# A change to a kernel

A Trainium2 kernel in raw Bass. Each change is traced through the code before it is run; then its result is given, and at the end why.

## The inputs

The reference program's inputs, by name, type and shape:

~~~text
x: float32 [16, 64, 256]
ctx_2048: float32 [16, 64, 256]
L0_xattn_w_in: float32 [192, 64]
L0_xattn_b_in: float32 [192]
L0_xattn_w_out: float32 [64, 64]
L0_xattn_b_out: float32 [64]
L0_xattn_w_ct: float32 [64, 64]
L0_xattn_b_ct: float32 [64]
L0_ffn_gate_w: float32 [8, 256]
L0_ffn_w1: float32 [8, 128, 256]
L0_ffn_w2: float32 [8, 256, 128]
L0_ffn_w3: float32 [8, 128, 256]
L0_ffn_ws1: float32 [128, 256]
L0_ffn_ws2: float32 [256, 128]
L0_ffn_ws3: float32 [128, 256]
~~~

## The kernel

This version passes the check below. Parts that the changes do not touch are left out, as marked.

~~~python
from contextlib import ExitStack
import concourse.bass as bass
from concourse import mybir
F32 = mybir.dt.float32
BF16 = mybir.dt.bfloat16
U32 = mybir.dt.uint32
ALU = mybir.AluOpType
ACT = mybir.ActivationFunctionType
P = 128
B, C, T = 16, 64, 256
PAIRS = B * C // P
HALVES = 4 * PAIRS
H, D = 8, 8
HG = 4
BAND = 64
W = P + BAND
NE, INTER = 8, 128
PARTS = 3
# ... lines 19 to 21 left out
NEG = -3.0e38
SLOTS = 5
LOADS = 3
TURNS = 2 * PARTS - 1
# ... lines 26 to 35 left out
    def wait(self, n=None, wait_ge=None):
        (wait_ge or type(self.eng).wait_ge)(self.eng, self.sem, self.base + (n or self.n))
# ... lines 38 to 45 left out
def build(nc, x, ctx_in, w_qkT, b_qk, w_vT, b_v, w_oT, b_o, w_ct, b_ct, gate_wT, w1T, w3T, w2T, ws1T, ws3T, ws2T, out):
    with ExitStack() as st:
# ... lines 48 to 54 left out
        st_ps = ps("st_ps", [P, 2, 512])
        h_ps = ps("h_ps", [P, 512])
        y_ps = ps("y_ps", [P, 512])
        pv_ps = ps("pv_ps", [P, 512])
        m_ps = ps("m_ps", [P, 512])
        q_dram = nc.dram_tensor("q_parts", (2, PARTS, D * H, T), BF16, kind="Internal").ap()
        k_dram = nc.dram_tensor("k_parts", (2, TURNS, D * H, T), BF16, kind="Internal").ap()
        wqk = sb("wqk", [P, 2, P])
        bqk = sb("bqk", [P, 2])
        wv = sb("wv", [P, P])
        bv = sb("bv", [P, 2, P])
        wo = sb("wo", [P, 2, C])
        wct = sb("wct", [P, P])
        bct = sb("bct", [P, 1])
        gw = sb("gw", [P, 2, NE])
# ... lines 70 to 72 left out
        ident = sb("ident", [P, P])
        identb = sb("identb", [P, P], BF16)
        band = sb("band", [P, 2, W])
        iota8 = sb("iota8", [P, NE])
        mhalf = sb("mhalf", [P, 1])
        zrows = sb("zrows", [PARTS, HG * T], BF16)
        xin = sb("xin", [P, T])
        xn = sb("xn", [P, T])
        stat1, mv1, ve1, nm1, rs1 = sb("stat1", [P, 6]), sb("mv1", [P, 2]), sb("ve1", [P, 1]), sb("nm1", [P, 1]), sb("rs1", [P, 1])
        parts = sb("parts", [P, 2, TURNS, T], BF16)
        rest = sb("rest", [P, 2, T])
        qs = sb("qs", [P, 4, HG, T], BF16)
# ... lines 85 to 87 left out
        mparts = sb("mparts", [P, 2, PARTS, 2 * HG], BF16)
        mrest = sb("mrest", [P, 2 * HG])
        mt = sb("mt", [PARTS * 2 * HG, 2, P], BF16)
        pt = sb("pt", [P, 2, 2, HG, W])
        v = sb("v", [P, 2, 2, H, 32])
        vnext = sb("vnext", [P, 2, P])
        o1 = sb("o1", [P, 16, 32])
        rden = sb("rden", [P, 16])
        o2 = sb("o2", [P, 16, 32])
        oT = sb("oT", [P, 2, 2 * T])
        ctx = sb("ctx", [P, T])
        xres = sb("xres", [P, T])
        y = sb("y", [P, T])
        x2 = sb("x2", [P, T])
        x2k = sb("x2k", [P, T])
        stat2, mv2, ve2, nm2, rs2 = sb("stat2", [P, 6]), sb("mv2", [P, 2]), sb("ve2", [P, 1]), sb("nm2", [P, 1]), sb("rs2", [P, 1])
        xn2 = sb("xn2", [P, T])
        xn2T = sb("xn2T", [P, 2, P])
        gT = sb("gT", [NE, P])
        gtop, gdif, gexp, gsum, grec = (sb("gtop", [P, 8]), sb("gdif", [P, NE]), sb("gexp", [P, NE]),
                                        sb("gsum", [P, 1]), sb("grec", [P, 1]))
        prob, ptop, pidx, pidf = sb("prob", [P, NE]), sb("ptop", [P, 8]), sb("pidx", [P, 8], U32), sb("pidf", [P, 2])
        pick, comb, combT, crow, cb = (sb("pick", [P, 2, NE]), sb("comb", [P, NE]), sb("combT", [NE, P]),
                                       sb("crow", [1, NE * P]), sb("cb", [P, NE * P]))
        th, u, g = sb("th", [P, 2 * P]), sb("u", [P, 2 * P]), sb("g", [P, 2, 2 * P])
        gwt = sb("gwt", [P, 2, 2, P])
        res = sb("res", [P, T])
# ... lines 115 to 121 left out
        S = {n: sem(n) for n in NAMES}
        loaded = [sem(f"loaded{j}") for j in range(4)]
        def hold(eng, sem, value):
            eng.wait_ge(sem, value).then_inc(S["held_" + HELD[eng.engine]], 1)
        def wait(eng, s, r, value, alone=False):
            i, low = r
            if value(low) > 0:
                (hold if alone or eng.engine == mybir.EngineType.SP else type(eng).wait_ge)(eng, S[s] if isinstance(s, str) else s, value(i))
        def run(eng, body, link=None, per=0):
# ... lines 131 to 140 left out
        def has_half(k):
            return 0 <= k < HALVES
        def has_pair(p):
            return 0 <= p < PAIRS
        block = st.enter_context(nc.Block())
        @block.sync
        def _(sp):
# ... lines 148 to 159 left out
            def stacks(i, low, off):
                slot = off % 4
                b, hh = slot // 2, slot % 2
# ... lines 163 to 212 left out
        def _(act):
# ... lines 214 to 225 left out
            act.dma_start(w2[:, 0:NE, :], w2T).then_inc(S["w_ffn_in"], 16)
            act.dma_start(w2[:, NE, :], ws2T).then_inc(S["w_ffn_in"], 16)
            def exp(r, j, n):
                i, low = r
                kt, g0 = n // 2, 2 * (n % 2)
                wait(act, "st_done", r, lambda i: 4 * (4 * i + j) + n + 1)
                if n == 0:
                    wait(act, "pv_done", r, lambda i: 4 * i + j - 1)
                act.activation(pt[:, j % 2, kt, g0:g0 + 2, :], st_ps[:, n % 2, 0:2 * W].rearrange("p (h w) -> p h w", h=2),
                               ACT.Exp, scale=float(D) ** -0.5).then_inc(S["exp_done"], 1)
# ... lines 236 to 244 stand in the diff
                wait(act, "hidden_ready", r, lambda i: SLOTS * (i + o) + s)
# ... lines 246 to 266 stand in the diff
                        act.copy(v[:, :, :, :, 0:D].rearrange("p a b h d -> p (a b h) d"),
                                 vnext[:, :, :].rearrange("p a (h d) -> p (a h) d", d=D)).then_inc(S["v_ready"], 1)
                    if j == 0 and tail:
                        tanh(r, -2, 3)
                    if j == 1 and tail:
                        tanh(r, -2, 4)
                    if j == 2 and mid:
# ... lines 274 to 279 stand in the diff
                    if j == 3 and mid:
# ... lines 281 to 296 stand in the diff
                    if j == 2 and mid:
                        wait(act, "x2_ready", r, lambda i: i)
                        wait(act, "res_ready", r, lambda i: i - 1)
                        act.copy(x2k[:, :], x2[:, :]).then_inc(S["x2k_ready"], 1)
            run(act, body)
        @block.gpsimd
        def _(pool):
# ... lines 304 to 323 left out
            def normalize(r, p, n, src, ve, nm, rs, dst, used):
# ... lines 325 to 328 left out
                pool.tensor_scalar(dst[:, :], src[:, :], nm[:, 0:1], rs[:, 0:1], ALU.add,
                                   ALU.mult).then_inc(S["xn_ready" if n == 1 else "xn2_ready"], 1)
            def band_cut(r, j, kt):
                wait(pool, "exp_done", r, lambda i: 4 * (4 * i + j) + 2 * kt + 2, alone=True)
                edge = BAND * (1 + kt)
                low_side = pt[:, j % 2, kt, :, 0:edge]
                high_side = pt[:, j % 2, kt, :, edge:W]
                pool.affine_select(out=low_side, in_=low_side, compare_op=ALU.is_ge, fill=0.0,
                                   base=BAND - BAND * kt, pattern=[[0, HG], [1, edge]],
                                   channel_multiplier=-1).then_inc(S["band_done"], 1)
# ... lines 339 to 350 stand in the diff
                pool.tensor_tensor(gwt[:, s % 2, :, :].rearrange("p e t -> p (e t)"), g[:, s % 2, :],
                                   cb[:, e0 * P:(e0 + 2) * P], ALU.mult).then_inc(S["gated_ready"], 1)
            def body(r):
                i, low = r
                mid, tail = has_pair(low - 1), has_pair(low - 2)
                for j in range(4):
                    here = has_half(4 * low + j)
# ... lines 358 to 384 stand in the diff
            link = Link(dve, S["dve_link"])
            dve.memset(wqk[:, :, :], 0.0).then_inc(S["zeros_ready"], 1)
            dve.memset(wv[:, :], 0.0).then_inc(S["zeros_ready"], 1)
            dve.memset(wo[:, :, :], 0.0).then_inc(S["zeros_ready"], 1)
            dve.memset(wct[:, :], 0.0).then_inc(S["zeros_ready"], 1)
            dve.memset(zrows[:, :].bitcast(U32), 0).then_inc(S["zeros_ready"], 1)
            def norm_stats(src, stat, mv, ve, nm, ready):
                link(dve.bn_stats(stat[:, :], src[:, :]))
                link.wait(wait_ge=hold)
                link(dve.bn_aggr(mv[:, :], stat[:, :]))
                link.wait()
                dve.tensor_scalar(nm[:, :], mv[:, 0:1], -1.0, None, ALU.mult)
                dve.tensor_scalar(ve[:, :], mv[:, 1:2], EPS, None, ALU.add).then_inc(S[ready], 1)
            def row_max(r, j, n):
                qt = n // 2
                wait(dve, "s_done", r, lambda i: 4 * (4 * i + j + 2) + n + 1, alone=True)
                for hd in range(2):
                    col = 2 * (2 * (n % 2) + hd) + qt
                    ins = dve.tensor_tensor_reduce(masked[:, 2 * n + hd, :], s_ps[:, n % 2, W * hd:W * hd + W], band[:, qt, :], 1.0, NEG,
                                                   ALU.add, ALU.max, mx[:, j % 2, col:col + 1])
                ins.then_inc(S["max_done"], 1)
            def max_head(r, j):
                wait(dve, "mt_done", r, lambda i: 4 * i + j + 1)
# ... lines 408 to 423 stand in the diff
                dve.transpose(o1[:, :, :].rearrange("p a b -> p (a b)"), pv_ps[:, :]).then_inc(S["pv_read"], 1)
            def divide_recip(r, b, p):
                wait(dve, "pv_read", r, lambda i: 2 * (i + p) + b + 1)
                link(dve.reciprocal(rden[:, :], o1[:, :, D]))
            def divide_back(r, b, p):
                link(dve.tensor_tensor(o2[:, :, 0:D], o1[:, :, 0:D], rden[:, :].unsqueeze(2).to_broadcast([P, 16, D]), ALU.mult))
                link.wait()
                wait(dve, "o_done", r, lambda i: i + p)
                dve.transpose(oT[:, b, :], o2[:, :, :].rearrange("p a b -> p (a b)")).then_inc(S["oT_ready"], 1)
            def hidden(r, o, s):
                n = len(experts_of(s)) * P
                wait(dve, "tanh_done", r, lambda i: SLOTS * (i + o) + s + 1)
                link(dve.scalar_tensor_tensor(out=u[:, 0:n], in0=th[:, 0:n], scalar=1.0, in1=h_ps[:, 0:n],
                                              op0=ALU.add, op1=ALU.mult))
                link.wait()
                if s == 0:
                    wait(dve, "down_done", r, lambda i: SLOTS * (i + o))
                    dst = gwt[:, 0, 0, :]
                else:
                    wait(dve, "gated_ready", r, lambda i: 4 * (i + o) + max(s - 2, 0))
# ... lines 444 to 569 stand in the diff
            def scores(r, j, n):
                slot, qt, g0 = (j + 2) % 4, n // 2, 2 * (n % 2)
                if n == 0:
                    wait(pe, loaded[slot], r, lambda i: 16 * LOADS * (i + (j + 2) // 4 + 1))
                wait(pe, "max_done", r, lambda i: 4 * (4 * i + j + 2) + n - 1)
                for hd in range(2):
                    ins = pe.matmul(s_ps[:, n % 2, W * hd:W * hd + W], qs[:, slot, g0 + hd, P * qt:P * qt + P],
                                    ks[:, slot, g0 + hd, BAND * qt:BAND * qt + W], start=True, stop=True)
                ins.then_inc(S["s_done"], 1)
            def scores_t(r, j, n):
                kt, g0 = n // 2, 2 * (n % 2)
# ... lines 581 to 596 stand in the diff
                b, hh = slot // 2, slot % 2
                wait(pe, "band_done", r, lambda i: 4 * (4 * i + j - 1) + 2 * kt + 2)
                if kt == 0:
                    wait(pe, "v_ready", r, lambda i: i + (j + 3) // 4)
                    if hh == 0:
                        wait(pe, "pv_read", r, lambda i: (4 * i + j - 1) // 2 if isinstance(i, int) else 2 * i + (j - 1) // 2)
                for gq in range(HG):
                    ins = pe.matmul(pv_ps[32 * gq:32 * gq + 32, T * hh + BAND * kt:T * hh + BAND * kt + W],
                                    v[:, kt, b, HG * hh + gq, :], pt[:, (j - 1) % 2, kt, gq, :],
                                    start=(kt == 0), stop=(kt == 1), skip_group_check=True)
                if kt == 1:
                    ins.then_inc(S["pv_done"], 1)
            def up(r, o, s):
# ... lines 610 to 615 left out
                for t, w in enumerate((w1, w3)):
                    for n, e in enumerate(es):
                        c0 = (2 * t + n) * P
                        for c in range(2):
                            ins = pe.matmul(h_ps[:, c0:c0 + P], w[:, c, e * INTER:(e + 1) * INTER], xn2T[:, c, :],
                                            start=(c == 0), stop=(c == 1))
                ins.then_inc(S["up_done"], 1)
            def down(r, o, s):
                es = experts_of(s)
                if s == 0:
                    wait(pe, "hidden_ready", r, lambda i: SLOTS * (i + o) + 1)
                    wait(pe, "res_ready", r, lambda i: i + o)
                else:
                    wait(pe, "gated_ready", r, lambda i: 4 * (i + o) + s)
                for n, e in enumerate(es):
# ... lines 631 to 748 stand in the diff
_IN = ["x", "ctx_in", "w_qkT", "b_qk", "w_vT", "b_v", "w_oT", "b_o", "w_ct", "b_ct", "gate_wT", "w1T", "w3T", "w2T",
       "ws1T", "ws3T", "ws2T"]
def kernel(x, ctx_2048, L0_xattn_w_in, L0_xattn_b_in, L0_xattn_w_out, L0_xattn_b_out, L0_xattn_w_ct, L0_xattn_b_ct,
           L0_ffn_gate_w, L0_ffn_w1, L0_ffn_w2, L0_ffn_w3, L0_ffn_ws1, L0_ffn_ws2, L0_ffn_ws3):
    import numpy as np
# ... lines 754 to 759 left out
    ins = {
# ... lines 761 to 781 left out
~~~

## The check

Each version is built for the chip and then run in the instruction-level simulator with its race detector on. The run must end, and the outputs must be finite and agree with the reference within bounds. A version can fail by a data race, a semaphore race, a deadlock, NaN or inf, wrong values, a read of memory that it has not written, or a refusal by the build. The simulator fills memory that was never written with NaN and refuses most reads of bytes that still belong to an earlier tile.

## Change 1, to the kernel above

~~~diff
--- before.py
+++ after.py
@@ -236,9 +236,9 @@
             def max_rows(r, j):
                 wait(act, "mt_done", r, lambda i: 4 * i + j + 2)
                 if has_half(4 * r[1] + j):
-                    wait(act, "st_done", r, lambda i: 4 * (4 * i + j) + 2)
+                    wait(act, "st_done", r, lambda i: 4 * (4 * i + j) + 1)
                 wait(act, "row_in", r, lambda i: 16 * (4 * i + j))
-                act.copy(mt[:, (j + 1) % 2, :], st_ps[0:PARTS * 2 * HG, 1, 2 * W:]).then_inc(S["mt_ready"], 1)
+                act.copy(mt[:, (j + 1) % 2, :], st_ps[0:PARTS * 2 * HG, 0, 2 * W:]).then_inc(S["mt_ready"], 1)
             def tanh(r, o, s):
                 n = len(experts_of(s)) * P
                 wait(act, "up_done", r, lambda i: SLOTS * (i + o) + s + 1)
@@ -246,21 +246,28 @@
                 act.activation(th[:, 0:n], h_ps[:, 0:n], ACT.Tanh, scale=0.5).then_inc(S["tanh_done"], 1)
             def body(r):
                 i, low = r
-                mid, tail = has_pair(low - 1), has_pair(low - 2)
+                mid, tail, new = has_pair(low - 1), has_pair(low - 2), has_pair(low + 1)
                 for j in range(4):
                     here = has_half(4 * low + j)
+                    if has_half(4 * low + j + 1):
+                        max_rows(r, j)
                     if here:
                         exp(r, j, 0)
-                    if j == 0 and has_pair(low + 1):
+                    if j == 3 and mid:
+                        wait(act, "gdif_ready", r, lambda i: i)
+                        act.activation(gexp[:, :], gdif[:, :], ACT.Exp, accum_out=gsum[:, :]).then_inc(S["gexp_ready"], 1)
+                        tanh(r, -1, 1)
+                    if j == 0 and new:
                         wait(act, "qk_done", r, lambda i: i + 2)
                         wait(act, "parts_out", r, lambda i: 16 * 4 * (i + 1))
                         for t in range(2):
                             act.activation(parts[:, t, 0, :], m_ps[:, T * t:T * t + T], ACT.Identity,
                                            bias=bqk[:, t:t + 1]).then_inc(S["part1_ready"], 1)
-                    if has_half(4 * low + j + 1):
-                        max_rows(r, j)
                     if here:
                         exp(r, j, 1)
+                    if j == 0 and new:
+                        wait(act, "rest_ready", r, lambda i: i + 2)
+                        act.copy(parts[:, :, 1, :], rest[:, :, :]).then_inc(S["part2_ready"], 1)
                     if j == 0 and has_pair(low):
                         wait(act, "vnext_ready", r, lambda i: i + 1)
                         wait(act, "pv_done", r, lambda i: 4 * i)
@@ -274,6 +281,9 @@
                         wait(act, "xt_done", r, lambda i: i)
                         wait(act, "up_done", r, lambda i: SLOTS * (i - 1))
                         act.copy(xn2T[:, :, :].rearrange("p c t -> p (c t)"), m_ps[:, 0:2 * P]).then_inc(S["xt_ready"], 1)
+                    if here:
+                        exp(r, j, 2)
+                    if j == 2 and mid:
                         wait(act, "gt_done", r, lambda i: i)
                         act.copy(gT[:, :], m_ps[0:NE, 0:P]).then_inc(S["gt_ready"], 1)
                         tanh(r, -1, 0)
@@ -281,16 +291,6 @@
                         wait(act, "combt_done", r, lambda i: i)
                         wait(act, "crow_in", r, lambda i: 16 * (i - 1))
                         act.copy(combT[:, :], m_ps[0:NE, 0:P]).then_inc(S["combt_ready"], 1)
-                        tanh(r, -1, 1)
-                    if here:
-                        exp(r, j, 2)
-                    if j == 0 and has_pair(low + 1):
-                        wait(act, "rest_ready", r, lambda i: i + 2)
-                        act.copy(parts[:, :, 1, :], rest[:, :, :]).then_inc(S["part2_ready"], 1)
-                    if j == 2 and mid:
-                        wait(act, "gdif_ready", r, lambda i: i)
-                        act.activation(gexp[:, :], gdif[:, :], ACT.Exp, accum_out=gsum[:, :]).then_inc(S["gexp_ready"], 1)
-                    if j == 3 and mid:
                         tanh(r, -1, 2)
                     if here:
                         exp(r, j, 3)
@@ -339,12 +339,13 @@
                 pool.affine_select(out=high_side, in_=high_side, compare_op=ALU.is_ge, fill=0.0,
                                    base=BAND + BAND * kt - edge, pattern=[[0, HG], [-1, W - edge]],
                                    channel_multiplier=1).then_inc(S["band_done"], 1)
+            def spread(r, o):
+                wait(pool, "gated_ready", r, lambda i: 4 * (i + o))
+                wait(pool, "crow_in", r, lambda i: 16 * (i + o + 1), alone=True)
+                pool.partition_broadcast(cb[:, :], crow[:, :], P).then_inc(S["cb_ready"], 1)
             def weigh(r, o, s):
                 e0 = experts_of(s)[0]
                 if s == 1:
-                    wait(pool, "gated_ready", r, lambda i: 4 * (i + o))
-                    wait(pool, "crow_in", r, lambda i: 16 * (i + o + 1), alone=True)
-                    pool.partition_broadcast(cb[:, :], crow[:, :], P).then_inc(S["cb_ready"], 1)
                     wait(pool, "cb_ready", r, lambda i: i + o + 1)
                 wait(pool, "hidden_ready", r, lambda i: SLOTS * (i + o) + s + 1)
                 wait(pool, "down_done", r, lambda i: SLOTS * (i + o) + s - 1)
@@ -358,27 +359,29 @@
                     if j == 0 and low == -1:
                         normalize(r, 1, 1, xin, ve1, nm1, rs1, xn, "v_done")
                         constants()
+                    if j == 0 and tail:
+                        weigh(r, -2, 1)
+                    if j == 1 and tail:
+                        weigh(r, -2, 3)
                     if here:
                         band_cut(r, j, 0)
-                    if j == 1 and tail:
-                        weigh(r, -2, 4)
-                    if here:
-                        band_cut(r, j, 1)
                     if j == 0 and has_pair(low + 1):
                         wait(pool, "parts_out", r, lambda i: 16 * 4 * (i + 1))
                         wait(pool, "part2_ready", r, lambda i: i + 2)
                         pool.tensor_tensor(parts[:, :, 2, :], rest[:, :, :], parts[:, :, 1, :],
                                            ALU.subtract).then_inc(S["parts_ready"], 1)
                     if j == 0 and tail:
-                        weigh(r, -2, 3)
+                        weigh(r, -2, 2)
                     if j == 1 and mid:
                         normalize(r, -1, 2, x2, ve2, nm2, rs2, xn2, "xt_done")
-                    if j == 3 and mid:
-                        weigh(r, -1, 1)
+                    if j == 1 and tail:
+                        weigh(r, -2, 4)
                     if j == 3 and has_pair(low + 2):
                         normalize(r, 2, 1, xin, ve1, nm1, rs1, xn, "v_done")
-                    if j == 3 and mid:
-                        weigh(r, -1, 2)
+                    if here:
+                        band_cut(r, j, 1)
+                    if j == 3 and mid:
+                        spread(r, -1)
             run(pool, body)
         @block.vector
         def _(dve):
@@ -408,16 +411,16 @@
                 wait(dve, "max_done", r, lambda i: 4 * (4 * i + j + 3))
                 dve.tensor_copy(mparts[:, j % 2, 0, :], mx[:, j % 2, :]).then_inc(S["head_ready"], 1)
             def max_part(r, j, step):
-                q = (j + 1) % 2
+                q = j % 2
                 if step == 0:
-                    wait(dve, "mparts_ready", r, lambda i: 4 * i + j + 1)
-                    wait(dve, "head_ready", r, lambda i: 4 * i + j + 2)
+                    wait(dve, "mparts_ready", r, lambda i: 4 * i + j + 2)
+                    wait(dve, "head_ready", r, lambda i: 4 * i + j + 3)
                     dve.tensor_tensor(mrest[:, :], mx[:, q, :], mparts[:, q, 0, :], ALU.subtract).then_inc(S["mrest_ready"], 1)
                 if step == 1:
-                    wait(dve, "mrest_ready", r, lambda i: 4 * i + j + 2)
+                    wait(dve, "mrest_ready", r, lambda i: 4 * i + j + 3)
                     dve.tensor_copy(mparts[:, q, 1, :], mrest[:, :]).then_inc(S["mid_ready"], 1)
                 if step == 2:
-                    wait(dve, "mid_ready", r, lambda i: 4 * i + j + 2)
+                    wait(dve, "mid_ready", r, lambda i: 4 * i + j + 3)
                     dve.tensor_tensor(mparts[:, q, 2, :], mrest[:, :], mparts[:, q, 1, :], ALU.subtract).then_inc(S["mparts_ready"], 1)
             def divide_turn(r, b, p):
                 wait(dve, "pv_done", r, lambda i: 4 * (i + p) + 2 * b + 2)
@@ -444,126 +447,144 @@
                     dst = g[:, s % 2, 0:n]
                 dve.scalar_tensor_tensor(out=dst, in0=u[:, 0:n], scalar=0.5, in1=h_ps[:, 2 * P:2 * P + n],
                                          op0=ALU.mult, op1=ALU.mult).then_inc(S["hidden_ready"], 1)
+            def first_rest(r):
+                wait(dve, "part1_ready", r, lambda i: 2 * (i + 2))
+                wait(dve, "parts_ready", r, lambda i: i + 1)
+                for t in range(2):
+                    ins = dve.scalar_tensor_tensor(out=rest[:, t, :], in0=m_ps[:, T * t:T * t + T],
+                                                   scalar=bqk[:, t:t + 1], in1=parts[:, t, 0, :],
+                                                   op0=ALU.add, op1=ALU.subtract)
+                ins.then_inc(S["rest_ready"], 1)
+            def part_copies(r):
+                wait(dve, "part2_ready", r, lambda i: i + 2)
+                wait(dve, "parts_out", r, lambda i: 16 * 4 * (i + 1))
+                dve.tensor_copy(parts[:, 1, PARTS:TURNS, :], parts[:, 1, 0:TURNS - PARTS, :]).then_inc(S["dup_ready"], 1)
+            def next_v(r):
+                if r[1] == -1:
+                    dve.wait_ge(S["w_v_in"], 16 * 6)
+                wait(dve, "v_done", r, lambda i: i + 2)
+                wait(dve, "v_ready", r, lambda i: i + 1)
+                dve.tensor_tensor(vnext[:, :, :].rearrange("p a d -> p (a d)"), m_ps[:, 0:2 * P],
+                                  bv[:, :, :].rearrange("p a d -> p (a d)"), ALU.add).then_inc(S["vnext_ready"], 1)
+            def gate(r):
+                wait(dve, "ctx_in", r, lambda i: 32 * i)
+                wait(dve, "ct_done", r, lambda i: i - 1)
+                wait(dve, "o_done", r, lambda i: i)
+                dve.scalar_tensor_tensor(out=y[:, :], in0=m_ps[:, 0:T], scalar=0.0, in1=ctx[:, :],
+                                         op0=ALU.max, op1=ALU.mult).then_inc(S["y_ready"], 1)
+            def residual(r):
+                if r[1] == 1:
+                    dve.wait_ge(S["w_ct_in"], 16 * 4)
+                wait(dve, "x2k_ready", r, lambda i: i - 1)
+                wait(dve, "xn2_ready", r, lambda i: i - 1)
+                wait(dve, "ct_done", r, lambda i: i)
+                dve.scalar_tensor_tensor(out=x2[:, :], in0=m_ps[:, 0:T], scalar=bct[:, 0:1], in1=xres[:, :],
+                                         op0=ALU.add, op1=ALU.add).then_inc(S["x2_ready"], 1)
+                wait(dve, "x2_ready", r, lambda i: i)
+                norm_stats(x2, stat2, mv2, ve2, nm2, "ve2_ready")
+            def result(r):
+                wait(dve, "x2k_ready", r, lambda i: i - 1)
+                wait(dve, "out_done", r, lambda i: 16 * (i - 2))
+                wait(dve, "down_done", r, lambda i: SLOTS * (i - 1))
+                dve.tensor_tensor(res[:, :], y_ps[:, 0:T], x2k[:, :], ALU.add).then_inc(S["res_ready"], 1)
             def body(r):
                 i, low = r
-                mid, tail = has_pair(low - 1), has_pair(low - 2)
+                mid, tail, new = has_pair(low - 1), has_pair(low - 2), has_pair(low + 1)
                 for j in range(4):
-                    ahead, rows = has_half(4 * low + j + 2), has_half(4 * low + j + 1)
+                    ahead = has_half(4 * low + j + 2)
                     b, p = {0: (1, -1), 3: (0, 0)}.get(j, (0, -99))
                     ends = has_pair(low + p)
-                    if rows:
-                        max_part(r, j, 0)
                     if ahead:
                         row_max(r, j, 0)
-                    if j == 0:
-                        if low == -1:
-                            dve.wait_ge(S["x_in"], 16)
-                            norm_stats(xin, stat1, mv1, ve1, nm1, "ve1_ready")
-                            dve.memset(qs[:, :, :, :].rearrange("p a b c -> p (a b c)").bitcast(U32), 0).then_inc(S["zeros_ready"], 1)
-                            dve.memset(v[:, :, :, :, :], 1.0).then_inc(S["consts_ready"], 1)
-                            dve.memset(o2[:, :, :], 1.0).then_inc(S["consts_ready"], 1)
-                            for e in range(NE):
-                                dve.memset(iota8[:, e:e + 1], float(e)).then_inc(S["consts_ready"], 1)
-                            dve.wait_ge(S["consts_ready"], 2 + NE)
-                            dve.wait_ge(S["ident_ready"], 2)
-                            dve.wait_ge(S["w_qk_in"], 16 * 8)
-                    if rows:
-                        max_part(r, j, 1)
+                    if j == 0 and low == -1:
+                        dve.wait_ge(S["x_in"], 16)
+                        norm_stats(xin, stat1, mv1, ve1, nm1, "ve1_ready")
+                        dve.memset(qs[:, :, :, :].rearrange("p a b c -> p (a b c)").bitcast(U32), 0).then_inc(S["zeros_ready"], 1)
+                        dve.memset(v[:, :, :, :, :], 1.0).then_inc(S["consts_ready"], 1)
+                        dve.memset(o2[:, :, :], 1.0).then_inc(S["consts_ready"], 1)
+                        for e in range(NE):
+                            dve.memset(iota8[:, e:e + 1], float(e)).then_inc(S["consts_ready"], 1)
+                        dve.wait_ge(S["consts_ready"], 2 + NE)
+                        dve.wait_ge(S["ident_ready"], 2)
+                        dve.wait_ge(S["w_qk_in"], 16 * 8)
+                    if j == 0 and new:
+                        first_rest(r)
+                    if j == 3 and mid:
+                        wait(dve, "gexp_ready", r, lambda i: i)
+                        link(dve.reciprocal(grec[:, :], gsum[:, :]))
                     if ends:
                         divide_turn(r, b, p)
-                    if j == 2 and tail:
-                        wait(dve, "x2k_ready", r, lambda i: i - 1)
-                        wait(dve, "out_done", r, lambda i: 16 * (i - 2))
-                        wait(dve, "down_done", r, lambda i: SLOTS * (i - 1))
-                        dve.tensor_tensor(res[:, :], y_ps[:, 0:T], x2k[:, :], ALU.add).then_inc(S["res_ready"], 1)
-                    if rows:
-                        max_part(r, j, 2)
-                    if j == 0 and has_pair(low + 1):
-                        wait(dve, "part1_ready", r, lambda i: 2 * (i + 2))
-                        wait(dve, "parts_ready", r, lambda i: i + 1)
-                        for t in range(2):
-                            ins = dve.scalar_tensor_tensor(out=rest[:, t, :], in0=m_ps[:, T * t:T * t + T],
-                                                           scalar=bqk[:, t:t + 1], in1=parts[:, t, 0, :],
-                                                           op0=ALU.add, op1=ALU.subtract)
-                        ins.then_inc(S["rest_ready"], 1)
+                    if j == 3 and mid:
+                        link.wait()
+                        link(dve.tensor_scalar(prob[:, :], gexp[:, :], grec[:, 0:1], None, ALU.mult))
+                        prob_at = link.n
+                    if ahead:
+                        row_max(r, j, 1)
+                    if j == 3 and mid:
+                        link.wait(prob_at, wait_ge=hold)
+                        link(dve.max(ptop[:, :], prob[:, :]))
+                        top_at = link.n
                     if ends:
                         divide_recip(r, b, p)
                         turned = link.n
+                    if j == 1 and mid:
+                        gate(r)
+                    if j == 2 and tail:
+                        result(r)
+                    if j == 3 and mid:
+                        link.wait(top_at, wait_ge=hold)
+                        link(dve.max_index(pidx[:, :], ptop[:, :], prob[:, :]))
+                        index_at = link.n
                     if ahead:
-                        row_max(r, j, 1)
-                    if ends:
-                        link.wait(turned)
-                        divide_back(r, b, p)
-                    if j == 0 and tail:
-                        hidden(r, -2, 3)
-                    if j == 1 and mid:
-                        wait(dve, "ctx_in", r, lambda i: 32 * i)
-                        wait(dve, "ct_done", r, lambda i: i - 1)
-                        wait(dve, "o_done", r, lambda i: i)
-                        dve.scalar_tensor_tensor(out=y[:, :], in0=m_ps[:, 0:T], scalar=0.0, in1=ctx[:, :],
-                                                 op0=ALU.max, op1=ALU.mult).then_inc(S["y_ready"], 1)
-                    if j == 1 and tail:
-                        hidden(r, -2, 4)
-                    if j == 1 and mid:
-                        if low == 1:
-                            dve.wait_ge(S["w_ct_in"], 16 * 4)
-                        wait(dve, "x2k_ready", r, lambda i: i - 1)
-                        wait(dve, "xn2_ready", r, lambda i: i - 1)
-                        wait(dve, "ct_done", r, lambda i: i)
-                        dve.scalar_tensor_tensor(out=x2[:, :], in0=m_ps[:, 0:T], scalar=bct[:, 0:1], in1=xres[:, :],
-                                                 op0=ALU.add, op1=ALU.add).then_inc(S["x2_ready"], 1)
-                        wait(dve, "x2_ready", r, lambda i: i)
-                        norm_stats(x2, stat2, mv2, ve2, nm2, "ve2_ready")
-                    if j == 2 and mid:
-                        wait(dve, "g_done", r, lambda i: i, alone=True)
-                        link(dve.max(gtop[:, :], m_ps[:, 0:NE]))
-                        turned = link.n
-                        hidden(r, -1, 0)
-                        link.wait(turned)
-                        dve.tensor_scalar(gdif[:, :], m_ps[:, 0:NE], gtop[:, 0:1], None,
-                                          ALU.subtract).then_inc(S["gdif_ready"], 1)
+                        row_max(r, j, 2)
+                    if j == 3 and mid:
+                        link.wait(index_at)
+                        link(dve.tensor_copy(pidf[:, :], pidx[:, 0:2]))
+                        float_at = link.n
                     if j == 3 and has_pair(low + 2):
                         wait(dve, "x_in", r, lambda i: 16 * (i + 3))
                         norm_stats(xin, stat1, mv1, ve1, nm1, "ve1_ready")
                     if j == 3 and mid:
-                        hidden(r, -1, 1)
-                    if ahead:
-                        row_max(r, j, 2)
-                    if j == 0 and has_pair(low + 1):
-                        wait(dve, "part2_ready", r, lambda i: i + 2)
-                        wait(dve, "parts_out", r, lambda i: 16 * 4 * (i + 1))
-                        dve.tensor_copy(parts[:, 1, PARTS:TURNS, :], parts[:, 1, 0:TURNS - PARTS, :]).then_inc(S["dup_ready"], 1)
-                        if low == -1:
-                            dve.wait_ge(S["w_v_in"], 16 * 6)
-                        wait(dve, "v_done", r, lambda i: i + 2)
-                        wait(dve, "v_ready", r, lambda i: i + 1)
-                        dve.tensor_tensor(vnext[:, :, :].rearrange("p a d -> p (a d)"), m_ps[:, 0:2 * P],
-                                          bv[:, :, :].rearrange("p a d -> p (a d)"), ALU.add).then_inc(S["vnext_ready"], 1)
-                    if j == 3 and mid:
-                        hidden(r, -1, 2)
-                    if j == 2 and mid:
-                        wait(dve, "gexp_ready", r, lambda i: i)
-                        link(dve.reciprocal(grec[:, :], gsum[:, :]))
-                        link.wait()
-                        link(dve.tensor_scalar(prob[:, :], gexp[:, :], grec[:, 0:1], None, ALU.mult))
-                        link.wait(wait_ge=hold)
-                        link(dve.max(ptop[:, :], prob[:, :]))
-                        turned = link.n
-                    if ahead:
-                        row_max(r, j, 3)
-                        max_head(r, j)
-                    if j == 2 and mid:
-                        link.wait(turned, wait_ge=hold)
-                        link(dve.max_index(pidx[:, :], ptop[:, :], prob[:, :]))
-                        link.wait()
-                        link(dve.tensor_copy(pidf[:, :], pidx[:, 0:2]))
-                        link.wait()
+                        link.wait(float_at)
                         for n in range(2):
                             link(dve.tensor_scalar(pick[:, n, :], iota8[:, :], pidf[:, n:n + 1], ptop[:, n:n + 1],
                                                    ALU.is_equal, ALU.mult))
                         link.wait()
                         wait(dve, "combt_done", r, lambda i: i - 1)
                         dve.tensor_tensor(comb[:, :], pick[:, 0, :], pick[:, 1, :], ALU.add).then_inc(S["comb_ready"], 1)
+                        hidden(r, -1, 1)
+                    if j == 1 and mid:
+                        residual(r)
+                    if ahead:
+                        row_max(r, j, 3)
+                        max_head(r, j)
+                    if ends:
+                        link.wait(turned)
+                        divide_back(r, b, p)
+                    if j == 0 and tail:
+                        hidden(r, -2, 3)
+                    if j == 1 and tail:
+                        hidden(r, -2, 4)
+                    if ahead:
+                        max_part(r, j, 0)
+                    if j == 0 and new:
+                        part_copies(r)
+                    if j == 2 and mid:
+                        hidden(r, -1, 0)
+                    if ahead:
+                        max_part(r, j, 1)
+                    if j == 0 and new:
+                        next_v(r)
+                    if j == 2 and mid:
+                        wait(dve, "g_done", r, lambda i: i, alone=True)
+                        link(dve.max(gtop[:, :], m_ps[:, 0:NE]))
+                        link.wait()
+                        dve.tensor_scalar(gdif[:, :], m_ps[:, 0:NE], gtop[:, 0:1], None,
+                                          ALU.subtract).then_inc(S["gdif_ready"], 1)
+                    if j == 3 and mid:
+                        hidden(r, -1, 2)
+                    if ahead:
+                        max_part(r, j, 2)
             run(dve, body, link, DVE_LINKS)
         @block.tensor
         def _(pe):
@@ -581,16 +602,17 @@
                 if n == 0:
                     wait(pe, "row_in", r, lambda i: 16 * (4 * i + j + 1))
                 wait(pe, "exp_done", r, lambda i: 4 * (4 * i + j) + n - 1)
-                if n == 3 and has_half(4 * r[1] + j + 1):
+                if n == 2 and has_half(4 * r[1] + j + 1):
                     wait(pe, "mt_ready", r, lambda i: 4 * i + j + 2)
                 for hd in range(2):
                     ins = pe.matmul(st_ps[:, n % 2, W * hd:W * hd + W], ks[:, j, g0 + hd, P * kt:P * kt + P],
                                     qs[:, j, g0 + hd, BAND * kt:BAND * kt + W], start=True, stop=True)
                 ins.then_inc(S["st_done"], 1)
             def turn_max(r, j):
-                wait(pe, "exp_done", r, lambda i: 4 * (4 * i + j))
+                wait(pe, "exp_done", r, lambda i: 4 * (4 * i + j) - 1)
+                wait(pe, "mt_ready", r, lambda i: 4 * i + j + 1)
                 wait(pe, "mparts_ready", r, lambda i: 4 * i + j + 2)
-                pe.matmul(st_ps[0:PARTS * 2 * HG, 1, 2 * W:], mparts[:, (j + 1) % 2, :, :].rearrange("p a b -> p (a b)"), identb[:, :],
+                pe.matmul(st_ps[0:PARTS * 2 * HG, 0, 2 * W:], mparts[:, (j + 1) % 2, :, :].rearrange("p a b -> p (a b)"), identb[:, :],
                           start=True, stop=True).then_inc(S["mt_done"], 1)
             def probs_v(r, j, kt):
                 slot = (j - 1) % 4
@@ -631,118 +653,142 @@
                     ins = pe.matmul(y_ps[:, 0:T], gwt[:, s % 2, n, :], w2[:, e, :],
                                     start=(s == 0), stop=(s == SLOTS - 1 and n == 1))
                 ins.then_inc(S["down_done"], 1)
+            def qk(r):
+                wait(pe, "combt_ready", r, lambda i: i - 1)
+                if r[1] == -1:
+                    pe.wait_ge(S["w_qk_in"], 16 * 8)
+                wait(pe, "xn_ready", r, lambda i: i + 2)
+                for t in range(2):
+                    ins = pe.matmul(m_ps[:, T * t:T * t + T], wqk[:, t, :], xn[:, :], start=True, stop=True)
+                ins.then_inc(S["qk_done"], 1)
+            def project_v(r):
+                wait(pe, "part1_ready", r, lambda i: 2 * (i + 2))
+                wait(pe, "rest_ready", r, lambda i: i + 2)
+                if r[1] == -1:
+                    pe.wait_ge(S["w_v_in"], 16 * 6)
+                for kt in range(2):
+                    ins = pe.matmul(m_ps[:, P * kt:P * kt + P], xn[:, P * kt:P * kt + P], wv[:, :], start=True, stop=True)
+                ins.then_inc(S["v_done"], 1)
+            def project_o(r):
+                wait(pe, "vnext_ready", r, lambda i: min(i + 2, PAIRS) if isinstance(i, int) else i + 2)
+                if r[1] == 1:
+                    pe.wait_ge(S["w_o_in"], 16 * 9)
+                wait(pe, "oT_ready", r, lambda i: 2 * i)
+                for b in range(2):
+                    for hh in range(2):
+                        ins = pe.matmul(m_ps[C * b:C * b + C, 0:T], wo[:, hh, :], oT[:, b, T * hh:T * hh + T],
+                                        start=(hh == 0), stop=(hh == 1))
+                ins.then_inc(S["o_done"], 1)
+            def project_ct(r):
+                if r[1] == 1:
+                    pe.wait_ge(S["w_ct_in"], 16 * 4)
+                wait(pe, "y_ready", r, lambda i: i)
+                pe.matmul(m_ps[:, 0:T], wct[:, :], y[:, :], start=True, stop=True).then_inc(S["ct_done"], 1)
+            def turn_x(r):
+                wait(pe, "x2_ready", r, lambda i: i)
+                wait(pe, "xn2_ready", r, lambda i: i)
+                for c in range(2):
+                    ins = pe.transpose(m_ps[:, P * c:P * c + P], xn2[:, P * c:P * c + P], ident[:, :])
+                ins.then_inc(S["xt_done"], 1)
+            def logits(r):
+                if r[1] == 1:
+                    pe.wait_ge(S["w_gate_in"], 16)
+                wait(pe, "xt_ready", r, lambda i: i)
+                for c in range(2):
+                    ins = pe.matmul(m_ps[0:NE, 0:P], gw[:, c, :], xn2T[:, c, :], start=(c == 0), stop=(c == 1))
+                ins.then_inc(S["gt_done"], 1)
+            def turn_logits(r):
+                wait(pe, "gt_ready", r, lambda i: i, alone=True)
+                pe.transpose(m_ps[:, 0:NE], gT[:, :], ident[0:NE, 0:NE]).then_inc(S["g_done"], 1)
+            def turn_comb(r):
+                wait(pe, "gdif_ready", r, lambda i: i)
+                wait(pe, "comb_ready", r, lambda i: i)
+                pe.transpose(m_ps[0:NE, 0:P], comb[:, :], ident[:, :]).then_inc(S["combt_done"], 1)
             def body(r):
                 i, low = r
-                mid, tail = has_pair(low - 1), has_pair(low - 2)
+                mid, tail, new = has_pair(low - 1), has_pair(low - 2), has_pair(low + 1)
                 for j in range(4):
                     here, ahead, rows, back = (has_half(4 * low + j + d) for d in (0, 2, 1, -1))
-                    def unit(n):
-                        if n == 1 and rows:
-                            turn_max(r, j)
+                    def s(n):
+                        if ahead:
+                            scores(r, j, n)
+                    def t(n):
                         if here:
                             scores_t(r, j, n)
-                        if ahead:
-                            scores(r, j, n)
-                    unit(0)
+                    def pv(*kts):
+                        if back:
+                            for kt in kts:
+                                probs_v(r, j, kt)
+                    if rows:
+                        turn_max(r, j)
+                    t(0)
+                    s(0)
                     if j == 0:
-                        if has_pair(low + 1):
-                            wait(pe, "combt_ready", r, lambda i: i - 1)
-                            if low == -1:
-                                pe.wait_ge(S["w_qk_in"], 16 * 8)
-                            wait(pe, "xn_ready", r, lambda i: i + 2)
-                            for t in range(2):
-                                ins = pe.matmul(m_ps[:, T * t:T * t + T], wqk[:, t, :], xn[:, :], start=True, stop=True)
-                            ins.then_inc(S["qk_done"], 1)
-                        if back:
-                            probs_v(r, 0, 0)
-                            probs_v(r, 0, 1)
-                        unit(1)
+                        if new:
+                            qk(r)
+                        s(1)
+                        t(1)
+                        pv(0, 1)
+                        s(2)
                         if tail:
                             up(r, -2, 3)
+                        t(2)
+                        s(3)
+                        if tail:
                             down(r, -2, 1)
-                        unit(2)
-                        if has_pair(low + 1):
-                            wait(pe, "part1_ready", r, lambda i: 2 * (i + 2))
-                            wait(pe, "rest_ready", r, lambda i: i + 2)
-                            if low == -1:
-                                pe.wait_ge(S["w_v_in"], 16 * 6)
-                            for kt in range(2):
-                                ins = pe.matmul(m_ps[:, P * kt:P * kt + P], xn[:, P * kt:P * kt + P], wv[:, :],
-                                                start=True, stop=True)
-                            ins.then_inc(S["v_done"], 1)
+                        t(3)
                         if tail:
                             down(r, -2, 2)
-                        unit(3)
+                        if new:
+                            project_v(r)
                     if j == 1:
-                        if back:
-                            probs_v(r, j, 0)
-                        unit(1)
+                        pv(0, 1)
+                        s(1)
+                        t(1)
                         if mid:
-                            wait(pe, "vnext_ready", r, lambda i: min(i + 2, PAIRS) if isinstance(i, int) else i + 2)
-                            if low == 1:
-                                pe.wait_ge(S["w_o_in"], 16 * 9)
-                            wait(pe, "oT_ready", r, lambda i: 2 * i)
-                            for b in range(2):
-                                for hh in range(2):
-                                    ins = pe.matmul(m_ps[C * b:C * b + C, 0:T], wo[:, hh, :], oT[:, b, T * hh:T * hh + T],
-                                                    start=(hh == 0), stop=(hh == 1))
-                            ins.then_inc(S["o_done"], 1)
+                            project_o(r)
                         if tail:
                             up(r, -2, 4)
-                        if back:
-                            probs_v(r, j, 1)
+                        s(2)
+                        t(2)
                         if mid:
-                            if low == 1:
-                                pe.wait_ge(S["w_ct_in"], 16 * 4)
-                            wait(pe, "y_ready", r, lambda i: i)
-                            pe.matmul(m_ps[:, 0:T], wct[:, :], y[:, :], start=True, stop=True).then_inc(S["ct_done"], 1)
-                        unit(2)
+                            project_ct(r)
+                        s(3)
                         if tail:
                             down(r, -2, 3)
-                        unit(3)
+                        t(3)
                     if j == 2:
+                        s(1)
+                        t(1)
                         if tail:
                             down(r, -2, 4)
-                        unit(1)
+                        s(2)
                         if mid:
-                            wait(pe, "x2_ready", r, lambda i: i)
-                            wait(pe, "xn2_ready", r, lambda i: i)
-                            for c in range(2):
-                                ins = pe.transpose(m_ps[:, P * c:P * c + P], xn2[:, P * c:P * c + P], ident[:, :])
-                            ins.then_inc(S["xt_done"], 1)
-                        if back:
-                            probs_v(r, j, 0)
+                            turn_x(r)
+                        t(2)
+                        s(3)
+                        pv(0, 1)
                         if mid:
-                            if low == 1:
-                                pe.wait_ge(S["w_gate_in"], 16)
-                            wait(pe, "xt_ready", r, lambda i: i)
-                            for c in range(2):
-                                ins = pe.matmul(m_ps[0:NE, 0:P], gw[:, c, :], xn2T[:, c, :], start=(c == 0), stop=(c == 1))
-                            ins.then_inc(S["gt_done"], 1)
+                            logits(r)
                             up(r, -1, 0)
-                        if back:
-                            probs_v(r, j, 1)
+                        t(3)
                         if mid:
-                            wait(pe, "gt_ready", r, lambda i: i, alone=True)
-                            pe.transpose(m_ps[:, 0:NE], gT[:, :], ident[0:NE, 0:NE]).then_inc(S["g_done"], 1)
-                        unit(2)
-                        unit(3)
+                            turn_logits(r)
+                    if j == 3:
                         if mid:
                             down(r, -1, 0)
-                    if j == 3:
-                        unit(1)
+                            up(r, -1, 1)
+                        s(1)
+                        t(1)
+                        pv(0, 1)
+                        s(2)
+                        t(2)
                         if mid:
-                            wait(pe, "gdif_ready", r, lambda i: i)
-                            wait(pe, "comb_ready", r, lambda i: i)
-                            pe.transpose(m_ps[0:NE, 0:P], comb[:, :], ident[:, :]).then_inc(S["combt_done"], 1)
-                            up(r, -1, 1)
-                        if back:
-                            probs_v(r, j, 0)
-                            probs_v(r, j, 1)
-                        unit(2)
+                            turn_comb(r)
+                        s(3)
                         if mid:
                             up(r, -1, 2)
-                        unit(3)
+                        t(3)
             pe.wait_ge(S["ident_ready"], 2)
             run(pe, body)
 DVE_LINKS = 21
~~~

### Trace

1. The hunks in order.
   - ACT `max_rows`: reads `st_ps` bank 0 instead of 1, with the `st_done` wait lowered by one.
   - ACT body: new places for `max_rows`, `gexp`, part 2, `tanh` and `exp(2)`.
   - Pool: `spread` is split out of `weigh`; `weigh` and `band_cut` move.
   - DVE `max_part`: slot `q` and its waits shift by one half.
   - DVE body: helpers are extracted and the router chain moves from j=2 to j=3.
   - PE `scores_t` and `turn_max`: bank 0, waits on `mt_ready`.
   - PE body: `m_ps`, `h_ps`, `y_ps` and `pv_ps` users are reordered.

2. Is bank 0 of `st_ps` free for `turn_max` at half k=4i+j? It waits `exp_done` 4k-1, which is exp(k-1, n=2), the last reader of bank 0 scores. It also waits `mt_ready` 4i+j+1, the previous maximum copy. At k=-1 these are negative and 0; `mt_done` becomes 1 and `max_rows` waits -4+3+2=1. At k=0 it waits `mt_ready` 1, which exists.

3. Can PE write bank 0 while ACT copies the maxima? PE issues `turn_max`, then t(0). ACT waits `st_done` 4k+1, which is t(0) complete. The next bank 0 writer is t(2), and `if n == 2 and has_half(...)` makes it wait `mt_ready` 4i+j+2. t(1) writes bank 1. Columns 384:512 hold the maxima and t(0) writes 0:384; `start=True` clears bits but not data, as the Trainium skill's PSUM page says. At k=31 there is no `turn_max`, and t(2) of k=30 already waited for the last copy.

4. `max_part` numbering. At (i,j) it now serves half h=4i+j+2, parity j%2, in the same trip as `max_head`. `head_ready` reaches h+1=4i+j+3, matching the wait. For i=-1, j=2, the waits are `mparts_ready` 0, `head_ready` 1, then `mrest_ready` 1 and `mid_ready` 1. `turn_max` at (i,j) serves 4i+j+1 and waits 4i+j+2, slot (j+1)%2, written one trip earlier. Overwriting `mparts[:, q]` is covered by the `mt_done` 4i+j+1 wait in `max_head` (half h-2). `mrest` reuse is covered by the previous `mparts_ready`.

5. Does `DVE_LINKS = 21` still hold? Two `norm_stats` give 4, two divides give 4, five `hidden` give 5, `gtop` gives 1, and the router chain (grec, prob, ptop, pidx, pidf, two picks) gives 7. The sum is 21. The number of hold waits in the chain is also unchanged.

6. Same-engine reads on DVE need waits, by the Vector page. `prob` follows `link.wait()` after `grec`; `max` follows `prob_at`; `max_index` follows `top_at`; the copy follows `index_at`; the picks follow `float_at`; `comb` follows `link.wait()`. `divide_back` waits `turned`. `gdif` now follows `link.wait()` after `gtop`. Every read has its wait.

7. `m_ps` hand-overs, one bank. qk waits `combt_ready` i-1. Part 1 is read by ACT, then `rest` by DVE after 2(i+2). `project_v` waits both. `project_o` waits `vnext_ready`, ct waits `y_ready`, xt waits `x2_ready`, logits waits `xt_ready`, `turn_logits` waits `gt_ready`, and `turn_comb` waits `gdif_ready`. Each reader finishes before the next writer, so no two engines meet in the bank.

8. Cycle check, j=0. PE runs t0, s0, qk, s1, t1, pv, s2, up3, t2, s3, down1, t3, down2, v. DVE `first_rest` needs part 1, which ACT makes after exp0; s2 needs only row_max 0, placed before it. `divide_turn` needs `pv_done` 4i, whose band cuts came in the previous j=3. ACT tanh3 precedes exp2, and up3 precedes t2. Pool weigh 1 needs hidden 1 and `cb`, both from the previous j=3. Weigh 2 needs `part2_ready`, which ACT issues after exp1 and `rest_ready`. `next_v` comes last among its needs, after down2. No cycle.

9. j=1. `project_o` precedes s2 and `gate` lies between row_max 1 and 2. `project_ct` precedes s3, and `residual` lies between row_max 2 and 3. pv waits band cut 1 of k-1, at the end of Pool's j=0, and `pv_read` 2i from DVE's j=0. Pool weigh 4 needs hidden 4 and down2; down3 needs weigh 3, first in Pool's j=1. These close.

10. j=2. down4 precedes s2, and `result` lies between row_max 1 and 2. `turn_x` precedes t2, and ACT copies `xn2T` before exp2. logits and up0 precede t3, while ACT does gT, tanh0, then exp3. DVE `hidden(0)` and `gtop` follow row_max 3. `turn_logits` needs only gT. No cycle.

11. j=3. ACT: exp0, gexp (gdif from j=2), tanh1, exp1, exp2, combT, tanh2, exp3. PE: down0, up1, s1, t1, pv, s2, t2, turn_comb, s3, up2, t3. `comb` stands after row_max 2, and s2 is before `turn_comb`; s3 needs only row_max 1. pv at slot 2 waits `pv_read` 2i+1, given by `divide_turn` after gexp. `hidden(1)` precedes row_max 3 and needs tanh1. This closes among the four engines.

12. One of the places that depend on the sync queue: DVE now waits `x_in` 16*(i+3) before `comb`; earlier `comb` came first. If the sync queue issued the x load behind the `crow` copy, which hangs on `combt_ready`, a cycle would form. Those lines are left out. The x load reuses `xin`, last read by the earlier normalize, so nothing printed ties it to `crow`.

13. `spread` and its buffers. It waits `gated_ready` 4(i-1), so all weighings of pair i-2 are done with `cb`. `cb_ready` becomes i; weigh 1 in the next trip waits (i+1)-2+1=i. `g[:, 1]` for hidden 3 waits gated 1, and `g[:, 0]` for hidden 4 waits gated 2. `gwt` reuse in weigh s waits `down_done` s-1. `gexp` reuse is guarded because `gdif` follows the DVE reads in order.

14. Edges. At low=-1, `first_rest` waits `parts_ready` 0 and `w_qk_in` is waited before it. At low=8, `new` and `rows` are false, and the router still runs. At low=9, only tail work remains, fed by `cb` from low=8. No new operand kind appears, so a build refusal has no source here.

15. Weighing. No printed line gives a fault. The riskiest new access is the maximum in `st_ps` bank 0, closed by `mt_ready` in t(2) and in `turn_max`. The remaining risk is a hang through the unseen order of the sync queue around `x_in` and `crow`. The forecast is a pass.

Verdict before the run: it passes the check (chance of passing: 80 in 100).

### Result

The version passed the check.

## Why change 1 passed

A near version failed with a data race:

~~~text
PsumBankConflict: PSUM bank conflict (core 0): PE WRITE(st_ps) and the earlier Activation READ(st_ps) both use PSUM bank 2, partitions 0-31, and nothing orders them: the earlier instruction is Activation instruction #24 and engine PE is only synchronized with Activation instructions through #23.
Prior Instruction I-381 : ACT TensorCopy wait:S[mt_done]>=1 out=[dt.bfloat16@mt_set:[[256, 24], [1, 128]]] in=[dt.float32@st_ps_set+384:[[1024, 24], [1, 128]]]  update:S[mt_ready]++1
[cut]
~~~

From that version to this one:

~~~diff
--- before.py
+++ after.py
@@ -611,4 +611,5 @@
             def turn_max(r, j):
                 wait(pe, "exp_done", r, lambda i: 4 * (4 * i + j) - 1)
+                wait(pe, "mt_ready", r, lambda i: 4 * i + j + 1)
                 wait(pe, "mparts_ready", r, lambda i: 4 * i + j + 2)
                 pe.matmul(st_ps[0:PARTS * 2 * HG, 0, 2 * W:], mparts[:, (j + 1) % 2, :, :].rearrange("p a b -> p (a b)"), identb[:, :],
~~~

The weak place is the first reuse of `st_ps[0:PARTS * 2 * HG, 0, 2 * W:]`. With k = 4i+j, the first `turn_max` is at k = -1 and ACT's `max_rows` copies its result, raising `mt_ready` to 1. At k = 0 the next `turn_max` writes the same bank. Its `exp_done` value is -1, so no wait is emitted, and `mparts_ready` 2 comes from the DVE chain at i = -1, j = 3, where the `mt_done` wait in `max_head` has value 0 and vanishes too, and no wait names the copy. The `n == 2` wait in `scores_t` cannot help, because k = -1 has no `scores_t`.

`wait(pe, "mt_ready", r, lambda i: 4 * i + j + 1)` has value 1 at k = 0 and orders the pair. The near version lacks only this line. Its message names ACT's copy with `wait:S[mt_done]>=1`, source `st_ps_set+384` (2W = 384), against a PE write, with PE synchronized only through Activation #23 and the copy being #24. That the PE write is `turn_max` at k = 0 is likely; the message does not name it.

From k = 1 on, `exp_done` 4k-1 and the `mt_ready` wait in t(2) already cover it. In the earlier kernel `unit(0)`, with its `row_in` wait, preceded `turn_max`. That likely ordered it after the copy, through sync lines left out. The rule, two engines never unordered in one bank and quadrant, is in the message and in the Trainium skill's PSUM page.

The trace in hindsight. The forecast was right. Step 2 decided it: it named the `mt_ready` 4i+j+1 wait and its value 1 at k = 0. It did not say that this line alone orders the pair there. Step 3 is false at one trip: "The next bank 0 writer is t(2)" fails at k = -1, where `scores_t` is not issued and the next writer is `turn_max` at k = 0. Step 2's wait covers that case. The other counts hold on recount, among them 21 links, `cb_ready` i and `pv_read` 2i+1. Step 12 rested on left-out sync lines; the pass settles that no hang arises there in the simulator. No chip run is shown.

To carry over. When a reused PSUM region's writer is moved ahead of other matmuls, check its first reuse in the prologue, where waits with values of zero or less vanish and guards inside skipped calls are absent.
